# Non-local block, two cross-attention layers and a GELU MLP

A Trainium2 kernel in raw Bass, and a series of changes to it. Each change is traced through the code, then its result is given.

The kernel handles the batch in two halves, each with eight 128-row tiles of `x` in SBUF. `l0` runs a non-local block with batch norm, two layers of eight two-head bodies run normalised cross-attention, and `mlp` adds a GELU block. Projections cycle through the four PSUM banks of `U`, and outside `l0` the fp32 operands are split into `_hi` and `_lo` parts so that three products form each matmul. In attention, `steps(kind)` lists unit halves (U), logits (L), probability transposes (T), value products (P) and, in a layer's first and last bodies, a normalisation (Z), and the engines follow that list. Counting semaphores order the engines: `a_unit` and `a_free` pass banks back and forth, the `a_` family passes softmax items, and the `ln_` family passes layer-norm steps, with starting credits `CR1`, `CR2` and `CR4`.

## The inputs

The reference program's inputs, by name, type and shape:

~~~text
x: float32 [8, 256, 512]
ctx_2048: float32 [8, 256, 512]
L0_xattn_theta_w: float32 [128, 256]
L0_xattn_theta_b: float32 [128]
L0_xattn_phi_w: float32 [128, 256]
L0_xattn_phi_b: float32 [128]
L0_xattn_g_w: float32 [128, 256]
L0_xattn_g_b: float32 [128]
L0_xattn_w_w: float32 [256, 128]
L0_xattn_w_b: float32 [256]
L0_xattn_bn_gamma: float32 [256]
L0_xattn_bn_beta: float32 [256]
L0_xattn_bn_mean: float32 [256]
L0_xattn_bn_var: float32 [256]
L1_xattn_ln1_scale: float32 [512]
L1_xattn_ln1_offset: float32 [512]
L1_xattn_wq1: float32 [512, 2048]
L1_xattn_bq1: float32 [2048]
L1_xattn_wk1: float32 [512, 2048]
L1_xattn_bk1: float32 [2048]
L1_xattn_wv1: float32 [512, 2048]
L1_xattn_bv1: float32 [2048]
L1_xattn_wo1: float32 [2048, 512]
L1_xattn_bo1: float32 [512]
L1_xattn_bias_k1: float32 [1, 1, 16, 128]
L1_xattn_bias_v1: float32 [1, 1, 16, 128]
L1_xattn_ln2_scale: float32 [512]
L1_xattn_ln2_offset: float32 [512]
L1_xattn_wq2: float32 [512, 2048]
L1_xattn_bq2: float32 [2048]
L1_xattn_wk2: float32 [512, 2048]
L1_xattn_bk2: float32 [2048]
L1_xattn_wv2: float32 [512, 2048]
L1_xattn_bv2: float32 [2048]
L1_xattn_wo2: float32 [2048, 512]
L1_xattn_bo2: float32 [512]
L1_xattn_bias_k2: float32 [1, 1, 16, 128]
L1_xattn_bias_v2: float32 [1, 1, 16, 128]
L1_xattn_ln_mlp_scale: float32 [512]
L1_xattn_ln_mlp_offset: float32 [512]
L1_xattn_w_fc1: float32 [512, 2048]
L1_xattn_b_fc1: float32 [2048]
L1_xattn_w_fc2: float32 [2048, 512]
L1_xattn_b_fc2: float32 [512]
~~~

## The kernel

This version passes the check below. Parts that the changes do not touch are left out, as marked.

~~~python
from contextlib import ExitStack
import numpy as np
import concourse.bass as bass
from concourse import mybir
F32 = mybir.dt.float32
F32R = mybir.dt.float32r
ALU = mybir.AluOpType
ACT = mybir.ActivationFunctionType
AX = mybir.AxisListType
B, TOK, D = 8, 256, 512
CI = 128
H, K, F = 16, 128, 2048
P = 128
EPS = 1e-5
HALVES = 2
HB = B // HALVES
TILES = HB * TOK // P
CH = D // P
LAYERS = 2
BODIES = H // 2
MBODIES = F // 256
HBODIES = LAYERS * BODIES
STREAM = HBODIES + MBODIES
SCALE = float(1.0 / np.sqrt(np.float32(K)))
ITEMS = 8
RING = 4
CR4, CR2, CR1 = 4, 2, 1
UNITS_A = [("q", 0, 0), ("q", 0, 1), ("k", 1, 0), ("k", 1, 1), ("v", 1, 0), ("v", 1, 1), ("q", 1, 0), ("q", 1, 1),
           ("w", 0, 0), ("w", 0, 1), ("K", 0, 0), ("w", 0, 2), ("w", 0, 3), ("K", 0, 1), ("V", 0, 0), ("V", 0, 1),
           ("w", 1, 0), ("w", 1, 1), ("w", 1, 2), ("w", 1, 3)]
UNITS = len(UNITS_A)
UNIT = {u: c for c, u in enumerate(UNITS_A)}
HI_UNITS = [c for c, u in enumerate(UNITS_A) if u[0] != "w"]
V_UNITS = [c for c, u in enumerate(UNITS_A) if u[0] in "vV"]
UNITS_M = {first: [("f", 0, 0), ("f", 0, 1)] + rest for first, rest in (
    (True, [("w", 0, t) for t in range(4)] + [("f", 1, 0), ("f", 1, 1)] + [("w", 1, t) for t in range(4)]),
    (False, [("f", 1, 0), ("f", 1, 1)] + [("w", p, t) for p in range(2) for t in range(4)]))}
MUNITS = 12
FIRST, MIDDLE, LAST = range(3)
W0_END = UNIT["w", 0, 3]
def steps(kind):
    halves = [(c, s) for c in range(2, 16) for s in ((1,) if UNITS_A[c][0] == "w" else (0, 1))]
    out = [("U", c, s) for c in (0, 1) for s in (0, 1)]
    def fill(n):
        for _ in range(n):
            out.append(("U", *halves.pop(0)))
    for j in range(ITEMS):
        out.append(("L", j))
        if j == 0:
            fill(3)
            continue
        out.append(("T", j - 1))
        fill(1)
        if (kind, j) in ((FIRST, 1), (LAST, ITEMS - 1)):
            out.append(("Z", kind == FIRST))
        fill(1)
        out.append(("P", j - 1))
        if j == ITEMS - 1:
            out.append(("T", j))
        fill(1)
    assert not halves
    w = [("U", UNIT["w", 1, t], 1) for t in range(4)]
    return out + [w[0], ("P", ITEMS - 1), *w[1:]]
def item(j):
    return j // 4, (j % 4) // 2, j % 2
ZUNITS = 2 * CH + 7 * HB
TO_V, TO_A = ("cT", "pg"), ("th", "M", "y", "wy")
def l0_units():
    units = [("pg", 0, 0), ("pg", 0, 1), ("th", 0, 0)]
    turns = [("cT", p, c) for p in range(2) for c in range(CH)]
    for b in range(HB):
        nxt = b + 1 < HB
# ... lines 73 to 78 left out
L0 = l0_units()
assert len(L0) == ZUNITS and ZUNITS % RING == 0
def l0_taken(c, by):
    return sum(u[0] in by for u in L0[:c + 1])
def bass_xattn(nc, x_in, ctx_in, thw, thb, pgw, pgb, www, bncol, wa, wk, wv, wb, hcol, vrow,
               lncol, f1col, orow, out):
    ctx = ExitStack()
    with ctx:
        def sb(name, shape, dt=F32):
            return ctx.enter_context(nc.sbuf_tensor(name, [P, *shape], dt))
        def pair(name, shape):
            return sb(name + "_hi", shape, F32R), sb(name + "_lo", shape, F32R)
        def sem(name):
            return ctx.enter_context(nc.semaphore(name))
        def f(ap):
            return ap.bitcast(F32)
        def over(names_shapes, first, size):
            at, made = first, []
            for name, shape in names_shapes:
                made.append(nc.alloc_sbuf_tensor_at(name, [P, *shape], F32, offset=at))
                at += 4 * int(np.prod(shape))
            assert at <= first + size
            return made
        def next_address():
            return -(-nc.sbuf_base // 32) * 32
# ... lines 104 to 116 left out
        PT = pair("PT", [2, 256])
# ... lines 118 to 149 left out
        U = ctx.enter_context(nc.psum_tensor("U", [P, RING, 512], F32))
        S = ctx.enter_context(nc.psum_tensor("S", [P, 2, 512], F32))
        T = ctx.enter_context(nc.psum_tensor("T", [P, 2, 256], F32))
        O = ctx.enter_context(nc.psum_tensor("O", [P, 512], F32))
# ... lines 154 to 161 left out
        hi_part = sem("hi_part")
        z_unit, z_free_v, z_free_a, z_hi, z_x = (sem("z_" + s) for s in ("unit", "free_v", "free_a", "hi", "x"))
        pro_unit, pro_hi, pro_v32, pro_free = (sem("pro_" + s) for s in ("unit", "hi", "v32", "free"))
        ln_stats, ln_mv, ln_eps, ln_rstd, ln_z = (sem("ln_" + s) for s in ("stats", "mv", "eps", "rstd", "z"))
        ln_T, ln_affine, ln_hi, ln_h, ln_bias = (sem("ln_" + s) for s in ("T", "affine", "hi", "h", "bias"))
        brow_in, apart = sem("brow_in"), sem("apart")
        a_unit, a_free, a_hi, a_v32 = (sem("a_" + s) for s in ("unit", "free", "hi", "v32"))
        a_logit, a_T, a_pv = (sem("a_" + s) for s in ("logit", "T", "pv"))
        a_rawmax, a_max, a_exp, a_rcp, a_prob = (sem("a_" + s) for s in ("rawmax", "max", "exp", "rcp", "prob"))
# ... lines 171 to 173 left out
        def bank(c):
            return U[:, c % RING, :]
        def qslot(part, h):
            return qT[part][:, h, :]
        def kview(part, p, h):
            return kT[part][:, p, h, :, 0:256]
        def vview(part, p, pair_of):
            return v[part][:, p, 2 * pair_of:2 * pair_of + 2, :]
        def two(ap):
            return ap.rearrange("p (a n) -> p a n", a=2)
        def wait_apart(eng, sem, value):
            eng.wait_ge(sem, value)
            eng.sem_inc(apart, 1)
        @block.sync
        def _(sp):
            def group(w, e):
                return w[bass.ds(e, 1)].rearrange("a p c n -> (a p) c n")
            def l0_inputs(half):
                for src, dst in ((pgw, wpg), (thw, wth), (www, www_s)):
                    sp.dma_start(dst[:], src).then_inc(l0_w, 16)
                sp.dma_start(pgb_s[:], pgb.partition_broadcast(P)).then_inc(l0_w, 16)
                for b in range(HB):
                    for src, dst, s in ((ctx_in, c0, l0_c), (x_in, x0, l0_x)):
                        sp.dma_start(dst[:, 2 * b:2 * b + 2, :],
                                     src[half * 2 + b // 2, 2 * (b % 2):2 * (b % 2) + 2].rearrange("t p n -> p t n")).then_inc(s[b], 16)
                    if (half, b) == (0, 0):
                        for dst, src in ((thb_s, thb), (bnc, bncol), (hc, hcol), (lnc, lncol), (f1c, f1col)):
                            sp.dma_start(dst[:], src).then_inc(consts_in, 16)
            def bias_row(l, row):
                sp.wait_ge(ln_bias, l * TILES + CR1)
                sp.dma_start(brow[:], orow[bass.ds(row, 1)].rearrange("a n -> (a n)").partition_broadcast(P)).then_inc(brow_in, 16)
            def weights(half, layer, g):
                e = layer * BODIES + g
                n = sp.snap(half * HBODIES + e)
                E = sp.snap(half * STREAM + e)
                wait_apart(sp, split["k"], n + 1)
                sp.wait_ge(split["o"], E + CR1)
                sp.dma_start(raw_ok[:], group(wb, e).rearrange("p c (a n) -> p (c a) n", n=256)).then_inc(raw_in["o"], 16)
                sp.wait_ge(split["q"], E + 1)
                sp.dma_start(raw_vq[:], group(wv, e + 1)).then_inc(raw_in["v"], 16)
                sp.dma_start(raw_vb[:], vrow[bass.ds(e + 1, 1)].rearrange("a b n -> (a b) n").partition_broadcast(P)).then_inc(raw_in["v"], 16)
                sp.wait_ge(split["o"], E + 1 + CR1)
                sp.dma_start(raw_ok[:], group(wk, e + 1)).then_inc(raw_in["k"], 16)
                sp.wait_ge(split["v"], n + 2)
                sp.dma_start(raw_vq[:], group(wa, e + 1)).then_inc(raw_in["q"], 16)
            for half in range(HALVES):
                sp.wait_ge(a_unit, half * (UNITS * HBODIES) + CR1)
                l0_inputs(half)
                if half == 0:
                    sp.dma_start(raw_ok[:], wk[0]).then_inc(raw_in["k"], 16)
                    sp.dma_start(raw_vq[:], wv[0]).then_inc(raw_in["v"], 16)
                    sp.dma_start(raw_vb[:], vrow[0].partition_broadcast(P)).then_inc(raw_in["v"], 16)
                    sp.wait_ge(split["v"], 1)
                    sp.dma_start(raw_vq[:], wa[0]).then_inc(raw_in["q"], 16)
                bias_row(half * 3, 0)
                with sp.Fori(0, LAYERS) as layer:
                    with sp.Fori(0, BODIES - 1) as g:
                        weights(half, layer, g)
                    bias_row(half * 3 + layer + 1, layer + 1)
                    weights(half, layer, BODIES - 1)
                sp.wait_ge(split["k"], half * HBODIES + HBODIES + 1)
                with sp.Fori(HBODIES, STREAM) as e:
                    sp.wait_ge(split["o"], half * STREAM + e + CR1)
                    sp.dma_start(raw_ok[:], group(wb, e).rearrange("p c (a n) -> p (c a) n", n=256)).then_inc(raw_in["o"], 16)
                    sp.wait_ge(split["q"], half * STREAM + e + 1)
                    sp.dma_start(raw_vq[:], group(wa, e + 1)).then_inc(raw_in["q"], 16)
        @block.gpsimd
        def _(pool):
# ... lines 242 to 250 left out
            def halve(hi_lo, raw, m, count, hi_count):
                wait_apart(pool, raw_in[m], count)
                pool.tensor_copy(hi_lo[0][:], raw if isinstance(raw, bass.AP) else raw[:]).then_inc(hi_part, 1)
                pool.wait_ge(hi_part, hi_count)
                return pool.tensor_tensor(hi_lo[1][:], raw if isinstance(raw, bass.AP) else raw[:], f(hi_lo[0][:]), ALU.subtract)
            def halve_v(done, hi_count):
                halve(wvs, raw_vq, "v", done * 32, hi_count)
                return pool.tensor_tensor(vb[:], raw_vb[:, 0, :], raw_vb[:, 1, :], ALU.subtract)
# ... lines 259 to 262 left out
            HI_HALF = 4 * HBODIES + 2 * MBODIES
            def rsqrt(l, p):
                pool.wait_ge(ln_eps, l * 2 + p + 1)
                pool.tensor_tensor(rstd[:], vpe[:], minus_half[:], ALU.pow).then_inc(ln_rstd, 1)
            def add_bias(l, p):
                pool.wait_ge(brow_in, l * 16 + 16)
                for t in range(4 * p, 4 * p + 4):
                    pool.wait_ge(ln_z, l * TILES + t + 1)
                    pool.tensor_tensor(x[:, t, :], x[:, t, :], brow[:], ALU.add).then_inc(ln_bias, 1)
            def attention(half, layer, g, kind):
                e = layer * BODIES + g
                n = pool.snap(half * HBODIES + e)
                E = pool.snap(half * STREAM + e)
# ... lines 276 to 285 left out
                halve(wks, raw_ok, "k", n * 16 + 32, hi0 + 2).then_inc(split["k"], 1)
                pool.wait_ge(a_free, n * UNITS + UNIT["v", 1, 1] + 1 + CR4)
                halve_v(n + 2, hi0 + 3).then_inc(split["v"], 1)
                pool.wait_ge(a_unit, n * UNITS + UNIT["q", 1, 1] + 1 + CR1)
# ... lines 290 to 293 left out
            def mlp(half, g, first):
                m = pool.snap(half * MBODIES + g)
                E = pool.snap(half * STREAM + g + HBODIES)
# ... lines 297 to 318 left out
        def _(pe):
# ... lines 320 to 323 left out
            def product(o, lhs, rhs, start, stop):
                pe.matmul(o, lhs[0], rhs[0], start=start, stop=False)
                pe.matmul(o, lhs[0], rhs[1], start=False, stop=False)
                return pe.matmul(o, lhs[1], rhs[0], start=False, stop=stop)
            def parts(pr, *ix):
                return tuple(t[(slice(None), *ix)] for t in pr)
            def proj_half(c, w, h, src, p, s):
                for ch in (2 * s, 2 * s + 1):
                    mm = product(bank(c), parts(w, ch, slice(h * P, h * P + P)),
                                 parts(src, ch, slice(p * 512, p * 512 + 512)), ch == 0, ch == CH - 1)
                return mm
            def v_half(c, p, pair_of, s):
                t = p * 512 + (2 * pair_of + s) * P
                for ch in range(CH):
                    mm = product(bank(c)[:, s * 256:s * 256 + 256], parts(cT, ch, slice(t, t + P)),
                                 parts(wvs, ch, slice(0, 256)), ch == 0, ch == CH - 1)
                return mm
            def out_tile(c, p, t):
                for h in range(2):
                    mm = product(bank(c), parts(oT, p, h, slice(t * P, t * P + P)),
                                 parts(wos, h, slice(0, D)), h == 0, h == 1)
                return mm
            def l0(half):
                pe.wait_ge(m_free, half * (8 * MBODIES) + CR4)
                pe.wait_ge(l0_w, half * 64 + 64)
                seen = set()
                for c, (kind, b, part) in enumerate(L0):
                    needs = {"cT": (l0_c[2 * b % HB], l0_c[(2 * b + 1) % HB]), "pg": (l0_c[b],), "th": (l0_x[b],)}.get(kind, ())
                    for s in needs:
                        if s not in seen:
                            seen.add(s)
                            pe.wait_ge(s, half * 16 + 16)
                    if c >= RING:
                        by = TO_V if L0[c - RING][0] in TO_V else TO_A
                        free, per = (z_free_v, l0_taken(ZUNITS, TO_V)) if by is TO_V else (z_free_a, l0_taken(ZUNITS, TO_A))
                        pe.wait_ge(free, half * per + l0_taken(c - RING, by))
                    nv, na = l0_taken(ZUNITS, TO_V), l0_taken(ZUNITS, TO_A)
                    o = bank(c)
                    if kind == "cT":
                        for t in range(4):
                            mm = pe.transpose(o[:, t * P:t * P + P], c0[:, 4 * b + t, part * P:part * P + P], ident[:])
                    elif kind == "pg":
                        for i in range(2):
                            ch = 2 * part + i
                            for tt in range(2):
                                mm = pe.matmul(o[:, i * 256:i * 256 + 256], c0[:, 2 * b + tt, ch * P:ch * P + P],
                                               wpg[:, tt, :], start=tt == 0, stop=tt == 1)
                    elif kind == "th":
                        for tt in range(2):
                            mm = pe.matmul(o, wth[:, tt, :], x0[:, 2 * b + tt, :], start=tt == 0, stop=tt == 1)
                    elif kind == "M":
                        pe.wait_ge(z_free_v, half * nv + l0_taken(L0.index(("pg", b, 1)), TO_V))
                        for ch in range(CH):
                            mm = pe.matmul(o[:, 0:P], pg[:, ch, 0:P], pg[:, ch, P:2 * P], start=ch == 0, stop=ch == CH - 1)
                    elif kind == "y":
                        pe.wait_ge(z_free_a, half * na + l0_taken(L0.index(("M", b, 0)), TO_A))
                        mm = pe.matmul(o, msb[:], th[:], start=True, stop=True)
                    else:
                        if part == 0:
                            pe.wait_ge(z_free_a, half * na + l0_taken(L0.index(("y", b, 0)), TO_A))
                        mm = pe.matmul(o, www_s[:, part * P:part * P + P], y[:], start=True, stop=True)
                    mm.then_inc(z_unit, 1)
            def prologue(half):
                pe.wait_ge(split["k"], half * HBODIES + 1)
                pe.wait_ge(split["v"], half * HBODIES + 1)
                for c in range(4):
                    pe.wait_ge(ln_affine, half * 24 + c + 1)
                    for s in range(2):
                        mm = proj_half(c, wks, c, cT, 0, s) if c < 2 else v_half(c, 0, c - 2, s)
                    mm.then_inc(pro_unit, 1)
            def norm(l, p, c, free, count):
                pe.wait_ge(ln_z, l * TILES + 4 * p + 4)
                for ch in range(CH):
                    pe.wait_ge(free, count - 3 + ch)
                    for t in range(4):
                        mm = pe.transpose(bank(c + ch)[:, t * P:t * P + P], z[:, t, ch * P:ch * P + P], ident[:])
                    mm.then_inc(ln_T, 1)
            def attention(half, layer, g, kind):
# ... lines 402 to 405 left out
                E = pe.snap(half * STREAM + e)
# ... lines 407 to 409 left out
                def unit(c, s, turned):
                    what, p, i = UNITS_A[c]
                    if s == 0 or what == "w":
                        pe.wait_ge(a_free, ub + c - RING + 1 + CR4)
                        if turned is not None:
                            pe.wait_ge(ln_affine, turned)
                    if c == 0 and s == 0:
                        pe.wait_ge(split["q"], E + 1)
                        if kind == FIRST:
                            pe.wait_ge(ln_h, l * 8 + 4 + CR2)
                    if (what, p, i, s, kind) == ("q", 1, 0, 0, FIRST):
                        pe.wait_ge(ln_h, l * 8 + 8 + CR2)
                    if (what, i, s) == ("K", 0, 0):
                        pe.wait_ge(split["k"], n + 2)
# ... lines 424 to 439 left out
                def logits(j):
                    p, h, b = item(j)
                    if b == 0:
                        pe.wait_ge(a_free, ub + UNIT["q", p, h] + 1 + CR4)
                    pe.wait_ge(a_exp, jb + j + CR1)
                    for qt in range(2):
# ... lines 446 to 482 left out
            def mlp(half, g, first):
                m = half * MBODIES + g
                E = pe.snap(half * STREAM + g + HBODIES)
# ... lines 486 to 488 left out
                for c, (what, p, i) in enumerate(units):
# ... lines 490 to 494 left out
                    if b_what == "w":
                        done = sum(u[0] == "w" for u in units[:c - RING + 1]) if c >= RING else c - 3
                        if not (first and c < 2):
                            pe.wait_ge(m_free, m * 8 + done + CR4)
                        else:
                            pe.wait_ge(a_free, (half + 1) * (UNITS * HBODIES) - 3 + c + CR4)
                    else:
                        pe.wait_ge(m_gelu, m * 4 + sum(u[0] == "f" for u in units[:c - RING + 1]))
                    if what == "f":
                        if first:
                            pe.wait_ge(ln_h, l * 8 + 4 * p + 4 + CR2)
                        for s in range(2):
                            mm = proj_half(c, wqs, i, hT, p, s)
                        mm.then_inc(m_unit, 1)
                    else:
                        if (p, i) == (0, 0):
                            pe.wait_ge(split["o"], E + 1 + CR1)
                        if i == 0:
                            pe.wait_ge(m_act, m * 4 + 2 * p + 2 + CR2)
                        out_tile(c, p, i).then_inc(m_unit, 1)
            def norm_mlp(l, m):
                pe.wait_ge(ln_z, l * TILES + 8)
                for ch in range(CH):
                    if ch < 2:
                        pe.wait_ge(a_free, (m + MBODIES) // MBODIES * (UNITS * HBODIES) - 1 + ch + CR4)
                    else:
                        pe.wait_ge(m_gelu, m * 4 + ch - 1)
# ... lines 522 to 539 left out
        def _(act):
            act.sem_inc(a_exp, CR1)
            act.sem_inc(stored, CR1)
            act.wait_ge(consts_in, 16 * 5)
            act.activation(bkx[0][:], hc[:, 2, :], ACT.Copy).then_inc(bk_hi, 1)
            ZU_A, ZU_V = l0_taken(ZUNITS, TO_A), l0_taken(ZUNITS, TO_V)
            def l0(half):
                for c, (kind, b, part) in enumerate(L0):
                    o = bank(c)
                    if kind == "pg":
                        continue
                    act.wait_ge(z_unit, half * ZUNITS + c + 1)
                    if kind == "cT":
                        act.activation(cT[0][:, part, b * 512:b * 512 + 512], o, ACT.Copy).then_inc(z_hi, 1)
                    elif kind == "th":
                        act.activation(th[:], o, ACT.Identity, bias=thb_s[:, 0:1]).then_inc(z_free_a, 1)
                    elif kind == "M":
                        act.activation(msb[:], o[:, 0:P], ACT.Copy, scale=1.0 / D).then_inc(z_free_a, 1)
                    elif kind == "y":
                        act.activation(y[:], o, ACT.Copy).then_inc(z_free_a, 1)
                    else:
                        k = 2 * b + part
                        if k == 0:
                            act.wait_ge(bn_ready, 1)
                        act.wait_ge(z_x, half * TILES + k - 1 + CR2)
                        act.activation(tmp[:, part, :], o, ACT.Identity, bias=bns[:, 1, part:part + 1],
                                       scale=bns[:, 0, part:part + 1]).then_inc(z_free_a, 1)
# ... lines 567 to 573 left out
            def norm(l, li, p, c):
                for ch in range(CH):
                    k = 4 * p + ch
                    wait_apart(act, ln_T, l * 8 + k + 1)
                    wait_apart(act, ln_h, l * 8 + k - 1 + CR2)
                    act.activation(aff[:, k % 2, :], bank(c + ch), ACT.Identity, bias=lnc[:, 1, bass.ds(li * CH + ch, 1)],
                                   scale=lnc[:, 0, bass.ds(li * CH + ch, 1)]).then_inc(ln_affine, 1)
            def attention(half, layer, g, kind):
                e = layer * BODIES + g
# ... lines 583 to 587 left out
                def unit_hi(c):
                    what, p, i = UNITS_A[c]
                    if what == "q":
                        wait_apart(act, a_unit, ub + c + 1 + CR1)
                        act.activation(qslot(0, i), bank(c), ACT.Identity,
                                       bias=hc[:, 0, bass.ds(head + i, 1)]).then_inc(a_hi, 1)
                    elif what in "kK":
                        wait_apart(act, a_unit, ub + c + 1 + CR1)
                        act.activation(kview(0, p, i), two(bank(c)), ACT.Identity,
                                       bias=hc[:, 1, bass.ds(head + i + 2 * (what == "K"), 1)]).then_inc(a_hi, 1)
                    elif what in "vV":
                        act.wait_ge(a_v32, vb4 + V_UNITS.index(c) + 1)
                        act.activation(vview(0, p, i), two(tmp[:, i, :]), ACT.Copy).then_inc(a_hi, 1)
                def softmax(j):
                    act.wait_ge(a_max, jb + j + 1)
                    act.wait_ge(a_T, jb + j - 1 + CR2)
                    for qt in range(2):
                        ins = act.activation(probs[:, j % 2, qt, 0:257], S[:, qt, 0:257], ACT.Exp,
                                             bias=nm[:, j % 2, qt:qt + 1], scale=SCALE,
                                             accum_out=sums[:, j % 2, qt:qt + 1])
                    ins.then_inc(a_exp, 1)
                def turned_hi(j):
                    act.wait_ge(a_T, jb + j + 1 + CR2)
                    act.wait_ge(a_pv, jb + j + CR1)
                    act.activation(PT[0][:], T[:], ACT.Copy).then_inc(a_pthi, 1)
                def o_hi(j):
                    p, h, b = item(j)
                    wait_apart(act, a_pv, jb + j + 1 + CR1)
                    act.activation(oT[0][:, p, h, b * 256:b * 256 + 256], O[:, 0:256], ACT.Identity,
                                   bias=hc[:, 3, bass.ds(head + h, 1)]).then_inc(a_ohi, 1)
                c_next = 0
                for what, *a in steps(kind):
                    if what == "U":
                        c_next = a[0] + 1
                        if a[1] == 1:
                            unit_hi(a[0])
                    elif what == "L":
                        if a[0] == 0:
                            softmax(0)
                    elif what == "T":
                        turned_hi(*a)
                        if a[0] + 1 < ITEMS:
                            softmax(a[0] + 1)
                    elif what == "P":
                        o_hi(*a)
                    elif kind == FIRST:
                        norm(half * 3 + layer, layer, a[0], c_next)
                    else:
                        norm(half * 3 + layer + 1, layer + 1, a[0], c_next)
            def mlp(half, g, first):
                m = half * MBODIES + g
                done = 0
                for c, (what, p, i) in enumerate(UNITS_M[first]):
                    if first and c == 2:
                        norm(half * 3 + 2, 2, 1, 2)
                    if what == "f":
                        wait_apart(act, m_unit, m * MUNITS + c + 1 + CR1)
                        wait_apart(act, m_act, m * 4 + done - 1 + CR2)
                        act.activation(tmp[:, i, :], bank(c), ACT.Gelu,
                                       bias=f1c[:, bass.ds(g * 2 + i, 1)]).then_inc(m_gelu, 1)
                        done += 1
            with act.Fori(0, HALVES) as half:
                l0(half)
                norm(half * 3, 0, 0, 0)
                act.wait_ge(z_x, half * TILES + TILES + CR2)
                for c in range(4):
                    kv_hi(c, 0, c, pro_unit, half * 2 + c - 1, half * 4 + c + 1, pro_hi, pro_v32, hc[:, 1, c % 2:c % 2 + 1])
                with act.Fori(0, LAYERS) as layer:
                    attention(half, layer, 0, FIRST)
                    with act.Fori(1, BODIES - 1) as g:
                        attention(half, layer, g, MIDDLE)
                    attention(half, layer, BODIES - 1, LAST)
                mlp(half, 0, True)
                with act.Fori(1, MBODIES) as g:
                    mlp(half, g, False)
                act.wait_ge(m_free, half * (8 * MBODIES) + 8 * MBODIES + CR4)
                for p in range(2):
                    act.dma_start(out[bass.ds(half * 2 + p, 1)].rearrange("a t p n -> p (a t) n"),
# ... lines 666 to 668 left out
        def _(dve):
            for s, k in ((m_free, CR4), (a_free, CR4), (z_x, CR2), (ln_h, CR2), (a_pt, CR1), (a_o, CR1), (m_act, CR2)):
                dve.sem_inc(s, k)
            dve.wait_ge(consts_in, 16 * 5)
            dve.tensor_scalar(bnt[:, 0, :], bnc[:, 3, :], EPS, None, ALU.add).then_inc(bn_step, 1)
            dve.wait_ge(bn_rstd, 1)
            dve.tensor_tensor(bns[:, 0, :], bnc[:, 0, :], bnt[:, 1, :], ALU.mult).then_inc(bn_step, 1)
            dve.tensor_tensor(bnt[:, 2, :], bnc[:, 4, :], bnc[:, 2, :], ALU.subtract).then_inc(bn_step, 1)
            dve.wait_ge(bn_step, 3)
            dve.tensor_tensor(bnt[:, 2, :], bnt[:, 2, :], bns[:, 0, :], ALU.mult).then_inc(bn_step, 1)
            dve.wait_ge(bn_step, 4)
            dve.tensor_tensor(bns[:, 1, :], bnt[:, 2, :], bnc[:, 1, :], ALU.add).then_inc(bn_ready, 1)
            dve.wait_ge(bk_hi, 1)
            dve.tensor_tensor(bkx[1][:], hc[:, 2, :], f(bkx[0][:]), ALU.subtract).then_inc(bk_lo, 1)
            dve.wait_ge(bk_lo, 1)
            def tile_stats(t):
                dve.bn_stats(stats[:, t % 4, :], x[:, t, :]).then_inc(ln_stats, 1)
            def moments(l, p):
                for t in range(4):
                    wait_apart(dve, ln_stats, l * 8 + 4 * p + t + 1)
                    dve.bn_aggr(mv[:, t, :], stats[:, t, :]).then_inc(ln_mv, 1)
                dve.wait_ge(ln_mv, l * 8 + 4 * p + 4)
                dve.tensor_scalar(vpe[:], mv[:, :, 1], EPS, None, ALU.add).then_inc(ln_eps, 1)
            def normalise(l, p):
                dve.wait_ge(ln_rstd, l * 2 + p + 1)
                for t in range(4):
                    dve.tensor_scalar(z[:, t, :], x[:, 4 * p + t, :], mv[:, t, 0:1], rstd[:, t:t + 1],
                                      ALU.subtract, ALU.mult).then_inc(ln_z, 1)
            def l0(half):
                his = 0
                for c, (kind, b, part) in enumerate(L0):
                    o = bank(c)
                    if kind == "cT":
                        his += 1
                        dve.wait_ge(z_hi, half * 8 + his)
                        to = slice(b * 512, b * 512 + 512)
                        dve.tensor_tensor(cT[1][:, part, to], o, f(cT[0][:, part, to]), ALU.subtract).then_inc(z_free_v, 1)
                    elif kind == "pg":
                        dve.wait_ge(z_unit, half * ZUNITS + c + 1)
                        dve.tensor_tensor(pg[:, 2 * part:2 * part + 2, :], two(o),
                                          pgb_s[:].unsqueeze(1).to_broadcast([P, 2, 256]), ALU.add).then_inc(z_free_v, 1)
                    elif kind == "wy":
                        k = 2 * b + part
                        if k == 0:
                            dve.wait_ge(stored, half * 32 + CR1)
                        dve.wait_ge(z_free_a, half * l0_taken(ZUNITS, TO_A) + l0_taken(c, TO_A))
                        dve.tensor_tensor(x[:, k, :], tmp[:, part, :], x0[:, k, :], ALU.add).then_inc(z_x, 1)
                        dve.wait_ge(z_x, half * TILES + k + 1 + CR2)
                        tile_stats(k)
                        if k == 3:
                            moments(half * 3, 0)
                        if k == 4:
                            normalise(half * 3, 0)
            def k_lo(c, p, h, hi, hi_count, col, bk_col):
                for part in range(2):
                    dve.tensor_copy(kT[part][:, p, h, :, 256:258],
                                    bk_col(f(bkx[part][:])).unsqueeze(2).to_broadcast([P, 2, 2]))
                dve.wait_ge(hi, hi_count)
                return dve.scalar_tensor_tensor(out=kview(1, p, h), in0=two(bank(c)), scalar=col,
                                                in1=f(kview(0, p, h)), op0=ALU.add, op1=ALU.subtract)
            def v_lo(c, p, i, v32, v_count, hi, hi_count):
                dve.tensor_tensor(two(tmp[:, i, :]), two(bank(c)), vb[:].unsqueeze(1).to_broadcast([P, 2, 256]),
                                  ALU.add).then_inc(v32, 1)
                dve.wait_ge(v32, v_count)
                dve.wait_ge(hi, hi_count)
                return dve.tensor_tensor(vview(1, p, i), two(tmp[:, i, :]), f(vview(0, p, i)), ALU.subtract)
            def prologue(half):
                dve.wait_ge(z_x, half * TILES + TILES + CR2)
                for c in range(4):
                    dve.wait_ge(pro_unit, half * 4 + c + 1)
                    if c < 2:
                        ins = k_lo(c, 0, c, pro_hi, half * 4 + c + 1, hc[:, 1, c:c + 1], lambda t, c=c: t[:, c:c + 1])
                    else:
                        ins = v_lo(c, 0, c - 2, pro_v32, half * 2 + c - 1, pro_hi, half * 4 + c + 1)
                    ins.then_inc(pro_free, 1)
            def spread(l, p):
                for ch in range(CH):
                    k = p * CH + ch
                    to = slice(p * 512, p * 512 + 512)
                    dve.wait_ge(ln_affine, l * 8 + k + 1)
                    dve.tensor_copy(hT[0][:, ch, to], aff[:, k % 2, :]).then_inc(ln_hi, 1)
                    dve.wait_ge(ln_hi, l * 8 + k + 1)
                    dve.tensor_tensor(hT[1][:, ch, to], aff[:, k % 2, :], f(hT[0][:, ch, to]), ALU.subtract).then_inc(ln_h, 1)
            def attention(half, layer, g, kind):
                e = layer * BODIES + g
                n = half * HBODIES + e
                ub = dve.snap(n * UNITS)
                jb = dve.snap(n * ITEMS)
                hb = dve.snap(n * len(HI_UNITS))
                vb4 = dve.snap(n * 4)
                head = dve.snap(e * 2)
                l = half * 3 + layer
                def unit_lo(c):
                    what, p, i = UNITS_A[c]
                    hi_count = hb + HI_UNITS.index(c) + 1 if c in HI_UNITS else None
                    if what == "q":
                        dve.wait_ge(a_hi, hi_count)
                        ins = dve.scalar_tensor_tensor(out=qslot(1, i), in0=bank(c), scalar=hc[:, 0, bass.ds(head + i, 1)],
                                                       in1=f(qslot(0, i)), op0=ALU.add, op1=ALU.subtract)
                    elif what in "kK":
                        at = head + i + 2 * (what == "K")
                        dve.wait_ge(a_unit, ub + c + 1 + CR1)
                        ins = k_lo(c, p, i, a_hi, hi_count, hc[:, 1, bass.ds(at, 1)], lambda t: t[:, bass.ds(at, 1)])
                    elif what in "vV":
                        if i == 0:
                            dve.wait_ge(split["v"], n + 1 + (what == "V"))
                        dve.wait_ge(a_unit, ub + c + 1 + CR1)
                        ins = v_lo(c, p, i, a_v32, vb4 + V_UNITS.index(c) + 1, a_hi, hi_count)
                    else:
                        if kind == FIRST and i == 0:
                            dve.wait_ge(ln_bias, l * 8 + 4 * p + 4 + CR1)
                        t = 4 * p + i
                        dve.wait_ge(a_unit, ub + c + 1 + CR1)
                        ins = dve.tensor_tensor(x[:, t, :], x[:, t, :], bank(c), ALU.add)
                    ins.then_inc(a_free, 1)
                def max_of(j):
                    dve.wait_ge(a_logit, jb + j + 1)
                    dve.tensor_reduce(mx[:, j % 2, :], S[:, :, 0:257], AX.X, ALU.max).then_inc(a_rawmax, 1)
                    dve.wait_ge(a_rawmax, jb + j + 1)
                    dve.tensor_scalar(nm[:, j % 2, :], mx[:, j % 2, :], -SCALE, None, ALU.mult).then_inc(a_max, 1)
                def divide(j):
                    r = j % 2
# ... lines 791 to 793 left out
                    for qt in range(2):
                        ins = dve.tensor_scalar(probs[:, r, qt, 0:256], probs[:, r, qt, 0:256], rs[:, r, qt:qt + 1], None, ALU.mult)
                    ins.then_inc(a_prob, 1)
                def turned_lo(j):
                    dve.wait_ge(a_pthi, jb + j + 1)
                    dve.tensor_tensor(PT[1][:], T[:], f(PT[0][:]), ALU.subtract).then_inc(a_pt, 1)
                def o_lo(j):
                    p, h, b = item(j)
                    to = slice(b * 256, b * 256 + 256)
                    dve.wait_ge(a_ohi, jb + j + 1)
                    dve.scalar_tensor_tensor(out=oT[1][:, p, h, to], in0=O[:, 0:256], scalar=hc[:, 3, bass.ds(head + h, 1)],
                                             in1=f(oT[0][:, p, h, to]), op0=ALU.add, op1=ALU.subtract).then_inc(a_o, 1)
                if kind == FIRST:
                    dve.wait_ge(z_x, half * TILES + TILES + CR2)
                    dve.wait_ge(a_free, ub + CR4)
                    moments(l, 1)
                for what, *a in steps(kind):
                    if what == "U":
                        c, s = a
                        if s == 1:
                            unit_lo(c)
                        if kind == FIRST and a == [UNIT["q", 0, 1], 1]:
                            normalise(l, 1)
                        if kind == LAST and UNITS_A[c][0] == "w":
                            dve.wait_ge(a_free, ub + c + 1 + CR4)
                            tile_stats(4 * UNITS_A[c][1] + UNITS_A[c][2])
                        if kind == LAST and c == W0_END:
                            moments(l + 1, 0)
                        if kind == LAST and a == [W0_END + 1, 0]:
                            normalise(l + 1, 0)
                    elif what == "L":
                        max_of(*a)
                        if a[0] == 0:
                            divide(0)
                    elif what == "T":
                        turned_lo(*a)
                        if a[0] + 1 < ITEMS:
                            divide(a[0] + 1)
                    elif what == "P":
                        o_lo(*a)
                    else:
                        spread(l if kind == FIRST else l + 1, a[0])
            def mlp(half, g, first):
                m = half * MBODIES + g
                l = half * 3 + 2
                fs = ws = 0
                if first:
                    dve.wait_ge(a_free, (half + 1) * (UNITS * HBODIES) + CR4)
                    moments(l, 1)
                    normalise(l, 1)
                for c, (what, p, i) in enumerate(UNITS_M[first]):
                    if first and c == 2:
                        spread(l, 1)
                    if what == "f":
                        fs += 1
                        dve.wait_ge(m_gelu, m * 4 + fs)
                        dve.tensor_copy(oT[0][:, p, i, :], tmp[:, i, :]).then_inc(m_hi, 1)
                        dve.wait_ge(m_hi, m * 4 + fs)
                        dve.tensor_tensor(oT[1][:, p, i, :], tmp[:, i, :], f(oT[0][:, p, i, :]), ALU.subtract).then_inc(m_act, 1)
                    else:
                        if first and i == 0:
                            dve.wait_ge(ln_bias, l * 8 + 4 * p + 4 + CR1)
                        t = 4 * p + i
                        dve.wait_ge(m_unit, m * MUNITS + c + 1 + CR1)
                        dve.tensor_tensor(x[:, t, :], x[:, t, :], bank(c), ALU.add).then_inc(m_free, 1)
            with dve.Fori(0, HALVES) as half:
                l0(half)
                spread(half * 3, 0)
                prologue(half)
                with dve.Fori(0, LAYERS) as layer:
                    attention(half, layer, 0, FIRST)
                    with dve.Fori(1, BODIES - 1) as g:
                        attention(half, layer, g, MIDDLE)
                    attention(half, layer, BODIES - 1, LAST)
                mlp(half, 0, True)
                with dve.Fori(1, MBODIES) as g:
                    mlp(half, g, False)
def _laid_out(i):
    a = {k.replace("L0_xattn_", "").replace("L1_xattn_", "L1"): np.ascontiguousarray(v) for k, v in i.items()}
    def col(vec):
        return vec.reshape(-1, P).T
    def heads(*vecs):
        c = col(np.concatenate([v.reshape(-1) for v in vecs]))
        return np.concatenate([c, c[:, :2]], 1)
    def in_groups(w):
        return w.reshape(CH, P, -1, 256).transpose(2, 1, 0, 3)
    def out_groups(w):
        return w.reshape(-1, 2, P, D).transpose(0, 2, 1, 3)
    def both(name):
        return [a[f"L1{name}1"], a[f"L1{name}2"]]
# ... lines 884 to 888 left out
    return {
        "x_in": a["x"].reshape(tiles),
        "ctx_in": a["ctx_2048"].reshape(tiles),
        "thw": a["theta_w"].T.reshape(2, P, CI).transpose(1, 0, 2),
        "thb": col(a["theta_b"]),
        "pgw": np.concatenate([a["phi_w"].T, a["g_w"].T], 1).reshape(2, P, 2 * CI).transpose(1, 0, 2),
        "pgb": np.concatenate([a["phi_b"], a["g_b"]]),
# ... lines 896 to 907 left out
def kernel(**inputs):
# ... lines 909 to 912 left out
    args = [nc.dram_tensor(k, v.shape, mybir.dt.from_np(v.dtype), kind="ExternalInput").ap() for k, v in arrays.items()]
    out = nc.dram_tensor("out", (HALVES * 2, 4, P, D), F32, kind="ExternalOutput").ap()
# ... lines 915 to 918 left out
~~~

## The check

Each version is built for the chip and then run in the instruction-level simulator with its race detector on. The run must end, and the outputs must be finite and agree with the reference within bounds. A version can fail by a data race (a PSUM bank conflict among them), a semaphore race, a deadlock, NaN or inf, wrong values, a read of memory that it has not written, or a refusal by the build. The simulator fills memory that was never written with NaN and refuses most reads of bytes that still belong to an earlier tile.

## Change 1, to the kernel above

~~~diff
--- before.py
+++ after.py
@@ -49,15 +49,20 @@
         if j == 0:
             fill(3)
             continue
+        fill(1)
         out.append(("T", j - 1))
         fill(1)
-        if (kind, j) in ((FIRST, 1), (LAST, ITEMS - 1)):
-            out.append(("Z", kind == FIRST))
-        fill(1)
+        if kind == FIRST and j == 2:
+            out.append(("Z", 1))
+        if kind == LAST and j == ITEMS - 1:
+            out.append(("P", j - 1))
+            fill(1)
+            out.append(("Z", 0))
+            continue
+        fill(j < ITEMS - 1)
         out.append(("P", j - 1))
-        if j == ITEMS - 1:
-            out.append(("T", j))
-        fill(1)
+        fill(j == ITEMS - 1)
+    out.append(("T", ITEMS - 1))
     assert not halves
     w = [("U", UNIT["w", 1, t], 1) for t in range(4)]
     return out + [w[0], ("P", ITEMS - 1), *w[1:]]
@@ -681,8 +686,8 @@
             dve.wait_ge(bk_hi, 1)
             dve.tensor_tensor(bkx[1][:], hc[:, 2, :], f(bkx[0][:]), ALU.subtract).then_inc(bk_lo, 1)
             dve.wait_ge(bk_lo, 1)
-            def tile_stats(t):
-                dve.bn_stats(stats[:, t % 4, :], x[:, t, :]).then_inc(ln_stats, 1)
+            def tile_stats(p, t):
+                dve.bn_stats(stats[:, t, :], x[:, 4 * p + t, :]).then_inc(ln_stats, 1)
             def moments(l, p):
                 for t in range(4):
                     wait_apart(dve, ln_stats, l * 8 + 4 * p + t + 1)
@@ -713,8 +718,9 @@
                             dve.wait_ge(stored, half * 32 + CR1)
                         dve.wait_ge(z_free_a, half * l0_taken(ZUNITS, TO_A) + l0_taken(c, TO_A))
                         dve.tensor_tensor(x[:, k, :], tmp[:, part, :], x0[:, k, :], ALU.add).then_inc(z_x, 1)
-                        dve.wait_ge(z_x, half * TILES + k + 1 + CR2)
-                        tile_stats(k)
+                        if k < 4:
+                            dve.wait_ge(z_x, half * TILES + k + 1 + CR2)
+                            tile_stats(0, k)
                         if k == 3:
                             moments(half * 3, 0)
                         if k == 4:
@@ -806,6 +812,8 @@
                 if kind == FIRST:
                     dve.wait_ge(z_x, half * TILES + TILES + CR2)
                     dve.wait_ge(a_free, ub + CR4)
+                    for t in range(4):
+                        tile_stats(1, t)
                     moments(l, 1)
                 for what, *a in steps(kind):
                     if what == "U":
@@ -814,9 +822,9 @@
                             unit_lo(c)
                         if kind == FIRST and a == [UNIT["q", 0, 1], 1]:
                             normalise(l, 1)
-                        if kind == LAST and UNITS_A[c][0] == "w":
+                        if kind == LAST and UNITS_A[c][:2] == ("w", 0):
                             dve.wait_ge(a_free, ub + c + 1 + CR4)
-                            tile_stats(4 * UNITS_A[c][1] + UNITS_A[c][2])
+                            tile_stats(0, UNITS_A[c][2])
                         if kind == LAST and c == W0_END:
                             moments(l + 1, 0)
                         if kind == LAST and a == [W0_END + 1, 0]:
@@ -839,6 +847,8 @@
                 fs = ws = 0
                 if first:
                     dve.wait_ge(a_free, (half + 1) * (UNITS * HBODIES) + CR4)
+                    for t in range(4):
+                        tile_stats(1, t)
                     moments(l, 1)
                     normalise(l, 1)
                 for c, (what, p, i) in enumerate(UNITS_M[first]):
~~~

The change reorders the T, P and Z entries in `steps` and has `tile_stats` take a half and a tile, with half-1 statistics now computed in one batch just before `moments(l, 1)`. Two things are to be checked: whether each Z entry falls where the banks from `c_next` on are free on every engine, and whether every `bn_stats` reads finished `x` tiles and keeps `ln_stats` in step with `moments`.

Each pass of j fills 3 halves, in both forms of j = 7 too, so the 24 entries of `halves` are used up. For FIRST, Z follows `("U", 5, 1)`, so `c_next` is 6 and the banks are 2, 3, 0, 1. For LAST it follows `("U", 15, 1)`, so `c_next` is 16 and the banks are 0 to 3. Their last holders are units 2 to 5 and 12 to 15, and each one's `unit_lo`, which raises `a_free`, stands earlier in the list. The FIRST entry also precedes `("U", 6, 0)`, whose unit waits on `ln_h` for half 1. Z meets whole, released units. T7 stays behind P6, as the `a_pv` wait in `turned_hi` needs, and the `w` units stay behind the P entries whose `oT` columns they read: unit 8 follows P2, unit 11 follows P3 and unit 16 follows P6.

`l0` issues four `tile_stats(0, k)` after `z_x` waits, and LAST issues four after `a_free` waits. The half-1 batches follow the full `z_x` count and `ub + CR4`, or `(half + 1) * (UNITS * HBODIES) + CR4`, so tiles 4 to 7 are finished. That is 4 increments before each `moments` and 8 per `l`, exactly what `l * 8 + 4 * p + t + 1` asks. A slot is rewritten only after the previous `moments` waited on `ln_mv` for all four aggregates. Both places hold.

Verdict: it passes the check.

Result: the version passed the check.

## Change 2, on top of change 1

~~~diff
--- before.py
+++ after.py
@@ -627,12 +627,9 @@
                         if a[1] == 1:
                             unit_hi(a[0])
                     elif what == "L":
-                        if a[0] == 0:
-                            softmax(0)
+                        softmax(*a)
                     elif what == "T":
                         turned_hi(*a)
-                        if a[0] + 1 < ITEMS:
-                            softmax(a[0] + 1)
                     elif what == "P":
                         o_hi(*a)
                     elif kind == FIRST:
~~~

The change keeps `steps` as it is and moves each scalar-engine `softmax(j)` with j > 0 from the end of T to the L entry of its own item. Two things are to be checked: whether the `a_T` wait in `softmax(j)` protects slot `j % 2` of `probs` in the new order, and whether no engine's wait before `a_max` for item j depends on scalar-engine work now placed after `softmax(j)`.

`softmax(j)` writes `probs[:, j % 2, ...]` after `act.wait_ge(a_T, jb + j - 1 + CR2)`. `turned_hi(j)` waits for its own turn at `jb + j + 1 + CR2`, so the softmax wait names turn j - 2, which used the same slot. For j = 2 that is turn 0, in the pass of j = 1; for j = 7 it is turn 5, in the pass of j = 6. For j = 0 and 1 it is turns 6 and 7 of the previous body. Each T entry lies ahead of L(j), so the slot is protected and the wait can be met.

Scalar work now behind `softmax(j)` is one U half and `turned_hi(j - 1)`. Their consumers, that unit's `unit_lo` and `turned_lo(j - 1)`, stand after `max_of(j)` on the Vector engine. `logits(j)` waits on `a_exp` for `softmax(j - 1)`, one L earlier, and for even j on `a_free` of units 0, 1, 6 and 7 in turn. Units 0 and 1 end before L(0), and units 6 and 7 in the pass of j = 3, before L(4). For LAST, P6, unit 15, Z and T7 all come after L(7). No wait leads back to work behind `softmax(j)`, so the circle never closes.

Verdict: it passes the check.

Result: the version passed the check.

## Change 3, to the kernel above

~~~diff
--- before.py
+++ after.py
@@ -47,17 +47,19 @@
     for j in range(ITEMS):
         out.append(("L", j))
         if j == 0:
-            fill(3)
+            fill(2)
             continue
+        fill(1)
         out.append(("T", j - 1))
         fill(1)
-        if (kind, j) in ((FIRST, 1), (LAST, ITEMS - 1)):
-            out.append(("Z", kind == FIRST))
+        if kind == LAST and j == ITEMS - 1:
+            out.append(("Z", 0))
         fill(1)
+        if kind == FIRST and j == 2:
+            out.append(("Z", 1))
         out.append(("P", j - 1))
-        if j == ITEMS - 1:
-            out.append(("T", j))
-        fill(1)
+    out.append(("T", ITEMS - 1))
+    fill(1)
     assert not halves
     w = [("U", UNIT["w", 1, t], 1) for t in range(4)]
     return out + [w[0], ("P", ITEMS - 1), *w[1:]]
@@ -741,6 +743,19 @@
                     else:
                         ins = v_lo(c, 0, c - 2, pro_v32, half * 2 + c - 1, pro_hi, half * 4 + c + 1)
                     ins.then_inc(pro_free, 1)
+            def moments(l, p):
+                for t in range(4):
+                    dve.bn_stats(stats[:, t, :], x[:, 4 * p + t, :]).then_inc(ln_stats, 1)
+                for t in range(4):
+                    wait_apart(dve, ln_stats, l * 8 + 4 * p + t + 1)
+                    dve.bn_aggr(mv[:, t, :], stats[:, t, :]).then_inc(ln_mv, 1)
+                dve.wait_ge(ln_mv, l * 8 + 4 * p + 4)
+                dve.tensor_scalar(vpe[:], mv[:, :, 1], EPS, None, ALU.add).then_inc(ln_eps, 1)
+            def normalise(l, p):
+                dve.wait_ge(ln_rstd, l * 2 + p + 1)
+                for t in range(4):
+                    dve.tensor_scalar(z[:, t, :], x[:, 4 * p + t, :], mv[:, t, 0:1], rstd[:, t:t + 1],
+                                      ALU.subtract, ALU.mult).then_inc(ln_z, 1)
             def spread(l, p):
                 for ch in range(CH):
                     k = p * CH + ch
@@ -814,10 +829,8 @@
                             unit_lo(c)
                         if kind == FIRST and a == [UNIT["q", 0, 1], 1]:
                             normalise(l, 1)
-                        if kind == LAST and UNITS_A[c][0] == "w":
-                            dve.wait_ge(a_free, ub + c + 1 + CR4)
-                            tile_stats(4 * UNITS_A[c][1] + UNITS_A[c][2])
-                        if kind == LAST and c == W0_END:
+                        if kind == LAST and a == [W0_END, 1]:
+                            dve.wait_ge(a_free, ub + W0_END + 1 + CR4)
                             moments(l + 1, 0)
                         if kind == LAST and a == [W0_END + 1, 0]:
                             normalise(l + 1, 0)
@@ -858,6 +871,9 @@
                         dve.tensor_tensor(x[:, t, :], x[:, t, :], bank(c), ALU.add).then_inc(m_free, 1)
             with dve.Fori(0, HALVES) as half:
                 l0(half)
+                dve.wait_ge(z_x, half * TILES + 4 + CR2)
+                moments(half * 3, 0)
+                normalise(half * 3, 0)
                 spread(half * 3, 0)
                 prologue(half)
                 with dve.Fori(0, LAYERS) as layer:
~~~

The change respaces `steps`, defines `moments` and `normalise` again with `bn_stats` inside `moments`, drops `tile_stats` from the attention loop, and calls both functions after `l0(half)`. Two things are to be checked: whether each Z entry still meets whole units and free banks at `c_next`, and whether `ln_stats`, `ln_mv`, `ln_eps` and `ln_z` advance exactly as their waits count, given the calls in `l0`.

The list fills 2 + 7 * 3 + 1 = 24 halves. For FIRST, Z follows `("U", 5, 1)`, so `c_next` is 6, ahead of unit 6, which reads half 1. For LAST it follows `("U", 14, 1)`, so `c_next` is 15. Units 2 to 5 and 11 to 14, the last holders of those banks, are whole and earlier in the list. This place holds.

`l0` still calls `tile_stats(k)` for every k and `moments(half * 3, 0)` at k = 3. The second `def moments` rebinds the name before `l0` is called, so that call runs the new body, whose own `bn_stats` writes `stats[:, 0..3, :]` again. Slots 0 to 2 are ordered: the `z_x` wait at k = 3, for 6, covers the add of `x` tile 3, issued after `tile_stats(2)`. Nothing waits on `tile_stats(3)` before the new `bn_stats` calls, so the second write of `stats[:, 3, :]` is unordered against the first, and this is a data race.

Both writes hold the same statistics, so a chip would survive that overlap. The second fault comes later: the repeated calls after `l0` raise `ln_z` to 8, releasing `add_bias` for half 1 too early.

Verdict: it fails with a data race.

Result: the version failed with a data race.

~~~text
RaceCondition: Single-core race (core 0)
WRITE(stats) without proper synchronization with prior op WRITE(stats) which is DVE instruction #24, but this WRITE is only synchronized with DVE instructions through #23.
Prior Instruction I-4467 : DVE BNStats wait:S[z_x]>=R[DVE_tmp_4464] out=[dt.float32@stats_set+18:[[24, 128], [1, 6]]] in=[dt.float32@x_set+1536:[[4096, 128], [1, 512]]]  update:S[ln_stats]++1
Current Instruction I-4471 : DVE BNStats out=[dt.float32@stats_set+18:[[24, 128], [1, 6]]] in=[dt.float32@x_set+1536:[[4096, 128], [1, 512]]]  update:S[ln_stats]++1
~~~
